# A change to a kernel

A Trainium2 kernel in raw Bass. Each change is traced through the code before it is run; then its result is given, and at the end why.

## The inputs

From the reference program:

~~~python
kernel_name = 'mk_dlrm_tower_d1_rec_r8_8b0d45'
~~~

The reference program's inputs, by name, type and shape:

~~~text
dense_ctx: float32 [2048, 16]
ids: int32 [2048, 39]
tbl_0: float32 [12500, 64]
tbl_1: float32 [125000, 64]
tbl_2: float32 [1000, 64]
tbl_3: float32 [1250, 64]
tbl_4: float32 [125000, 64]
tbl_5: float32 [1000, 64]
tbl_6: float32 [125000, 64]
tbl_7: float32 [1000, 64]
tbl_8: float32 [1000, 64]
tbl_9: float32 [1250, 64]
tbl_10: float32 [1250, 64]
tbl_11: float32 [12500, 64]
tbl_12: float32 [1000, 64]
tbl_13: float32 [12500, 64]
tbl_14: float32 [1000, 64]
tbl_15: float32 [1250, 64]
tbl_16: float32 [1250, 64]
tbl_17: float32 [1250, 64]
tbl_18: float32 [1250, 64]
tbl_19: float32 [1000, 64]
tbl_20: float32 [1000, 64]
tbl_21: float32 [12500, 64]
tbl_22: float32 [1000, 64]
tbl_23: float32 [1000, 64]
tbl_24: float32 [1250, 64]
tbl_25: float32 [12500, 64]
tbl_26: float32 [12500, 64]
tbl_27: float32 [1250, 64]
tbl_28: float32 [1000, 64]
tbl_29: float32 [1000, 64]
tbl_30: float32 [1000, 64]
tbl_31: float32 [12500, 64]
tbl_32: float32 [1000, 64]
tbl_33: float32 [1250, 64]
tbl_34: float32 [1250, 64]
tbl_35: float32 [1000, 64]
tbl_36: float32 [1250, 64]
tbl_37: float32 [1000, 64]
tbl_38: float32 [1000, 64]
W_top1: float32 [272, 512]
b_top1: float32 [512]
W_top2: float32 [512, 256]
b_top2: float32 [256]
W_top3: float32 [256, 1]
L0_rec_p_weight: float32 [4096, 256]
~~~

## The kernel

This version passes the check below. Lines that stand in the diff are not repeated here, as marked.

~~~python
import concourse.bass as bass
from concourse import mybir
from contextlib import ExitStack
BATCH = 2048
EMB = 64
OUTER = 256
HID1 = 512
HID2 = 256
DENSE = 16
P = 128
TILES = BATCH // P
CHUNK_TILES = 4
CHUNKS = TILES // CHUNK_TILES
# ... lines 14 to 45 stand in the diff
    ACT = mybir.ActivationFunctionType
    AX = mybir.AxisListType
    FIELDS = len(tables)
# ... lines 49 to 55 stand in the diff
        def ps(name, shape):
            return ctx.enter_context(nc.psum_tensor(name, shape, fp32))
        def sem(name):
# ... lines 59 to 75 stand in the diff
        z_sb = late[:, 0:2 * CB].rearrange("p (m b) -> p m b", m=2)
        h1_sb = late[:, 2 * CB:6 * CB].rearrange("p (m b) -> p m b", m=4)
        h2_sb = late[:, 6 * CB:8 * CB].rearrange("p (m b) -> p m b", m=2)
        w1_sb = sb("w1_sb", [P, OUTER // P, HID1], fp32)
        w1d_sb = sb("w1d_sb", [DENSE, HID1], fp32)
        w2_sb = sb("w2_sb", [P, HID1 // P, HID2], fp32)
        w3_sb = sb("w3_sb", [P, HID2 // P], fp32)
        b1_sb = sb("b1_sb", [P, HID1 // P], fp32)
        b2_sb = sb("b2_sb", [P, HID2 // P], fp32)
        dense_sb = sb("dense_sb", [P, TILES, DENSE], fp32)
        dense_t = sb("dense_t", [DENSE, TILES * P], fp32)
        hot_sum = sb("hot_sum", [P, CHUNK_TILES, EMB], fp32)
# ... lines 88 to 119 stand in the diff
        pair_w_ready = sem("pair_w_ready")
        hot_summed = sem("hot_summed")
        slot_free = sem("slot_free")
        s_ready = sem("s_ready")
        rep_done = sem("rep_done")
        rep_copied = sem("rep_copied")
        rot_done = sem("rot_done")
        prod_ready = sem("prod_ready")
        prod_used = sem("prod_used")
        z_copied = sem("z_copied")
        h1_done = sem("h1_done")
        h1_ready = sem("h1_ready")
        h2_done = sem("h2_done")
# ... lines 133 to 179 stand in the diff
            sp.wait_ge(out_landed, 16)
        @block.gpsimd
        def _(pool):
            with pool.Fori(0, CHUNKS // 2) as pair:
                for u in range(2 * CHUNK_TILES):
                    pool.wait_ge(index_landed[u], (pair + 1) * 16)
                    pool.wait_ge(slot_free, pair * (2 * CHUNK_TILES) + u + 1)
                    pool.sem_inc(tiles_begun, 1)
                    for g, f in enumerate(cold):
                        nc.gpsimd.indirect_dma_start(
                            out=gathered[:, u, g, :], out_offset=None, in_=tables[f],
                            in_offset=bass.IndirectOffsetOnAxis(ap=index[:, u, f:f + 1], axis=0),
# ... lines 192 to 197 stand in the diff
            with nc.allow_non_contiguous_dma(reason="a few hundred single elements"):
# ... lines 199 to 396 stand in the diff
                    for m in range(2):
                        last = nc.tensor.matmul(z_ps[:, m, :], wa[0:rows, k, m * P:(m + 1) * P],
                                                prod[0:rows, k % PRODS, :], start=k == 0, stop=k == PAIR_TILES - 1)
# ... lines 400 to 426 stand in the diff
def kernel(**inputs):
    import numpy as np
    import concourse.bacc as bacc
    from concourse.bass_utils import run_bass_kernel_spmd
    arrays = {f"in_{name}": np.ascontiguousarray(inputs[name]) for name in _INS}
    arrays["in_eye"] = np.eye(P, dtype=np.float32)
    lane = np.arange(P)[:, None]
    arrays["in_row_of"] = np.concatenate(
        [lane * j + np.arange(j)[None, :] for j in (SMALL_J, MID_J)], axis=1).astype(np.float32)
    nc = bacc.Bacc("TRN2", target_bir_lowering=False, num_devices=1)
    ap = {name: nc.dram_tensor(name, a.shape, mybir.dt.from_np(a.dtype), kind="ExternalInput").ap()
          for name, a in arrays.items()}
    y = nc.dram_tensor("y", (BATCH, 1), mybir.dt.float32, kind="ExternalOutput").ap()
    tower(nc, ap["in_dense_ctx"], ap["in_ids"], [ap[f"in_{t}"] for t in _TABLES], ap["in_W_top1"], ap["in_b_top1"],
          ap["in_W_top2"], ap["in_b_top2"], ap["in_W_top3"], ap["in_L0_rec_p_weight"], ap["in_eye"], ap["in_row_of"], y)
    return run_bass_kernel_spmd(nc, [arrays], core_ids=[0]).results[0]["y"]
~~~

## The check

Each version is built for the chip and then run in the instruction-level simulator with its race detector on. The run must end, and the outputs must be finite and agree with the reference within bounds. A version can fail by a data race, a semaphore race, a deadlock, NaN or inf, wrong values, a read of memory that it has not written, or a refusal by the build. The simulator fills memory that was never written with NaN and refuses most reads of bytes that still belong to an earlier tile.

## Change 1, to the kernel above

~~~diff
--- before.py
+++ after.py
@@ -14,32 +14,25 @@
 CB = CHUNK_TILES * P
 ROWS_P = 125
 SMALL_J, MID_J = 8, 10
-N_SMALL, N_MID = 16, 4
+N_SMALL, N_MID = 16, 2
 N_HOT = N_SMALL + N_MID
+HALF = N_SMALL // 2
+SEGMENTS = [(0, HALF, SMALL_J), (HALF, HALF, SMALL_J), (N_SMALL, N_MID, MID_J)]
 KT_CHUNK = N_SMALL * SMALL_J + N_MID * MID_J
+BUILT = [sum(n * j for _, n, j in SEGMENTS[:g]) for g in range(len(SEGMENTS))]
 PARTS = 3
 SLOTS = MID_J
 AHEAD = SMALL_J
-STAGES = 4
 ROTS = EMB // 2
 PAIR_TILES = ROTS // 2 + 1
 TURN = ROTS // 2
+WRAP = EMB - 2 * TURN + 1
 PRODS = 3
 def split_tables(rows):
     small = [f for f, r in enumerate(rows) if r == SMALL_J * ROWS_P][:N_SMALL]
     mid = [f for f, r in enumerate(rows) if r == MID_J * ROWS_P][:N_MID]
     hot = small + mid
     return hot, [f for f in range(len(rows)) if f not in hot]
-def pair_pieces(d0):
-    cut = [0] + ([TURN] if d0 == 0 else []) + [EMB - d0 - TURN + 1]
-    out = [(a, b - a, [(0, TURN, 0)]) for a, b in zip(cut, cut[1:])]
-    for i in range(cut[-1], min(EMB, EMB - d0)):
-        n = EMB - d0 - i
-        out.append((i, 1, [(0, n, 0), (n, TURN - n, EMB)]))
-    if d0:
-        out.append((EMB - d0, d0, [(0, TURN, EMB)]))
-    return out
-PIECES = {TURN: pair_pieces(TURN), 0: pair_pieces(0)}
 def tower(nc, dense_ctx, ids, tables, w1, b1, w2, b2, w3, w_pair, eye, row_of, out):
     fp32, bf16, fp16, i32 = mybir.dt.float32, mybir.dt.bfloat16, mybir.dt.float16, mybir.dt.int32
     ALU = mybir.AluOpType
@@ -49,7 +42,8 @@
     hot, cold = split_tables([t.shape[0] for t in tables])
     COLD = len(cold)
     J = [SMALL_J] * N_SMALL + [MID_J] * N_MID
-    KT0 = [sum(J[:n]) for n in range(N_HOT)]
+    ids_rows = nc.dram_tensor("ids_rows", (CHUNKS, N_HOT, CB), fp16)
+    around = nc.dram_tensor("around", (2, EMB - WRAP, 2 * TURN, OUTER), fp32)
     with ExitStack() as ctx:
         def sb(name, shape, dt):
             return ctx.enter_context(nc.sbuf_tensor(name, shape, dt))
@@ -59,17 +53,20 @@
             return ctx.enter_context(nc.semaphore(name))
         ids_sb = sb("ids_sb", [P, TILES, FIELDS], i32)
         index = sb("index", [P, 2 * CHUNK_TILES, FIELDS], i32)
-        ids_hot = sb("ids_hot", [P, CHUNKS * N_HOT + 2, CHUNK_TILES], fp16)
+        ids_hot = sb("ids_hot", [P, TILES, N_HOT], fp16)
+        ids_bc = sb("ids_bc", [P, N_HOT * CB], fp16)
         eye_sb = sb("eye_sb", [P, P], fp32)
         eye_h = sb("eye_h", [P, P], fp16)
         row_sb = sb("row_sb", [P, SMALL_J + MID_J], fp32)
-        stage = sb("stage", [P, STAGES, MID_J * EMB], fp32)
-        rest = sb("rest", [P, 2, MID_J * EMB], fp32)
-        parts = sb("parts", [P, KT_CHUNK, PARTS, EMB], bf16)
-        parts_flat = parts[:, :, :, :].rearrange("p k s e -> p (k s e)")
+        early = sb("early", [P, 4 * MID_J * EMB], fp32)
+        stage = early[:, 0:2 * MID_J * EMB].rearrange("p (h x) -> p h x", h=2)
+        rest = early[:, 2 * MID_J * EMB:].rearrange("p (h x) -> p h x", h=2)
+        prod = early[:, 0:PRODS * CB].rearrange("p (k b) -> p k b", k=PRODS)
+        s_rep = early[:, PRODS * CB:(PRODS + 1) * CB]
+        parts = sb("parts", [P, KT_CHUNK * PARTS * EMB], bf16)
         gathered = sb("gathered", [P, 2 * CHUNK_TILES, COLD, EMB], fp32)
-        ids_bc = sb("ids_bc", [P, 2, CB], fp16)
         onehot = sb("onehot", [P, SLOTS, CB], bf16)
+        ids_t = sb("ids_t", [N_HOT, TILES * P], fp16)
         wa = sb("wa", [P, PAIR_TILES, OUTER], fp32)
         late = sb("late", [P, PAIR_TILES * OUTER], fp32)
         wb = late[:, :].rearrange("p (k o) -> p k o", k=PAIR_TILES)
@@ -88,32 +85,32 @@
         cold_sum = sb("cold_sum", [P, CHUNK_TILES, EMB], fp32)
         s_ext = sb("s_ext", [P, CHUNK_TILES, 3, EMB], fp32)
         s_row = s_ext[:, :, :, :].rearrange("p t c e -> p t (c e)")
-        s_rep = sb("s_rep", [P, CB], fp32)
-        prod = sb("prod", [P, PRODS, CB], fp32)
         y_sb = sb("y_sb", [P, TILES], fp32)
-        acc_ps = ps("acc_ps", [P, 2, 512])
-        bc_ps = ps("bc_ps", [P, 2, 512])
+        acc_ps = ps("acc_ps", [P, 4, 512])
         rot_ps = ps("rot_ps", [P, 2, 512])
         z_ps = ps("z_ps", [P, 2, 512])
         ids_landed = sem("ids_landed")
         index_landed = [sem(f"index_landed{i}") for i in range(2 * CHUNK_TILES)]
         const_landed = sem("const_landed")
-        table_landed = [sem(f"table_landed{i}") for i in range(STAGES)]
+        table_landed = [sem(f"table_landed{i}") for i in range(2)]
         weight_landed = sem("weight_landed")
+        around_landed = sem("around_landed")
         pair_w_landed = sem("pair_w_landed")
         tile_landed = [sem(f"tile_landed{i}") for i in range(2 * CHUNK_TILES)]
         tiles_begun = sem("tiles_begun")
         out_landed = sem("out_landed")
         ids_hot_ready = sem("ids_hot_ready")
         eye_h_ready = sem("eye_h_ready")
+        ids_tr = sem("ids_tr")
+        ids_t_ready = sem("ids_t_ready")
+        ids_stored = sem("ids_stored")
+        ids_bc_landed = [sem(f"ids_bc_landed{i}") for i in range(2)]
         hi_ready = sem("hi_ready")
         rest_ready = sem("rest_ready")
         mid_ready = sem("mid_ready")
         lo_ready = sem("lo_ready")
         dense_tr = sem("dense_tr")
         dense_ready = sem("dense_ready")
-        bc_done = sem("bc_done")
-        bc_copied = sem("bc_copied")
         hot_ready = sem("hot_ready")
         hot_free = sem("hot_free")
         wb_cleared = sem("wb_cleared")
@@ -133,47 +130,60 @@
         h2_ready = sem("h2_ready")
         y_done = sem("y_done")
         y_copied = sem("y_copied")
-        PAIR_LOADS = 2 * (1 + sum(len(runs) for d in PIECES for _, _, runs in PIECES[d])) - 1
         COPIES = [[CHUNK_TILES * EMB, P], [0, 3], [1, EMB]]
+        PAIR_LOADS = 2 * (2 * 3 + 1)
         block = ctx.enter_context(nc.Block())
+        def segment_pairs(eng, g):
+            first, n, j = SEGMENTS[g]
+            return eng.Fori(0, n // 2), first, j
         @block.sync
         def _(sp):
-            ids_t = ids.rearrange("(p t) f -> p t f", p=P)
-            for u in range(2):
-                sp.dma_start(index[:, u, :], ids_t[:, u, :]).then_inc(index_landed[u], 16)
-            sp.dma_start(ids_sb[:, :, :], ids.rearrange("(p t) f -> p t f", p=P)).then_inc(ids_landed, 16)
+            ids_tiles = ids.rearrange("(p t) f -> p t f", p=P)
+            sp.dma_start(index[:, 0, :], ids_tiles[:, 0, :]).then_inc(index_landed[0], 16)
+            sp.dma_start(ids_sb[:, :, :], ids_tiles).then_inc(ids_landed, 16)
             sp.dma_start(eye_sb[:, :], eye).then_inc(const_landed, 16)
             sp.dma_start(row_sb[:, :], row_of).then_inc(const_landed, 16)
+            sp.dma_start(index[:, 1, :], ids_tiles[:, 1, :]).then_inc(index_landed[1], 16)
+            def load_table(n):
+                sp.dma_start(stage[0:ROWS_P, n % 2, 0:J[n] * EMB],
+                             tables[hot[n]].rearrange("(p j) e -> p (j e)", j=J[n])).then_inc(table_landed[n % 2], 16)
+            load_table(0)
+            load_table(1)
             sp.dma_start(dense_sb[:, :, :], dense_ctx.rearrange("(p t) f -> p t f", p=P)).then_inc(const_landed, 16)
             for u in range(2, 2 * CHUNK_TILES):
-                sp.dma_start(index[:, u, :], ids_t[:, u, :]).then_inc(index_landed[u], 16)
-            for n, f in enumerate(hot):
-                if n >= STAGES:
-                    sp.wait_ge(lo_ready, n - STAGES + 1)
-                sp.dma_start(stage[0:ROWS_P, n % STAGES, 0:J[n] * EMB],
-                             tables[f].rearrange("(p j) e -> p (j e)", j=J[n])).then_inc(table_landed[n % STAGES], 16)
+                sp.dma_start(index[:, u, :], ids_tiles[:, u, :]).then_inc(index_landed[u], 16)
+            steps = [(EMB, 1), (1, EMB)]
+            for a, (step_i, step_j) in enumerate(steps):
+                for half, j in enumerate((EMB - TURN, 0)):
+                    src = bass.AP(w_pair.tensor, (WRAP * step_i + j * step_j) * OUTER,
+                                  [[step_i * OUTER, EMB - WRAP], [step_j * OUTER, TURN], [1, OUTER]])
+                    sp.dma_start(around[a, :, half * TURN:(half + 1) * TURN, :], src).then_inc(around_landed, 16)
+            for n in range(2, N_HOT):
+                sp.wait_ge(rest_ready, n - 1)
+                load_table(n)
             sp.wait_ge(wb_cleared, 1)
-            def load_pairs(at, i, n, d, k, n_k, wrap):
-                j = i + d + k - wrap
-                for dst, base, step_i, step_k in ((wa, EMB * i + j, EMB + 1, 1), (wb, EMB * j + i, EMB + 1, EMB)):
-                    src = bass.AP(w_pair.tensor, base * OUTER, [[step_i * OUTER, n], [step_k * OUTER, n_k], [1, OUTER]])
-                    if dst is wb and d == 0 and k == 0:
-                        if n_k > 1:
-                            src = bass.AP(w_pair.tensor, (base + EMB) * OUTER,
-                                          [[step_i * OUTER, n], [step_k * OUTER, n_k - 1], [1, OUTER]])
-                            sp.dma_start(dst[at:at + n, 1:n_k, :], src).then_inc(pair_w_landed, 16)
-                    else:
-                        sp.dma_start(dst[at:at + n, k:k + n_k, :], src).then_inc(pair_w_landed, 16)
-            for at0, d in ((0, TURN), (EMB, 0)):
-                for i, n, runs in PIECES[d]:
-                    at = at0 + (i - (TURN if at0 else 0)) % EMB
-                    for k, n_k, wrap in runs:
-                        load_pairs(at, i, n, d, k, n_k, wrap)
-            load_pairs(0, 0, ROTS, TURN, TURN, 1, 0)
+            for a, (dst, (step_i, step_j)) in enumerate(zip((wa, wb), steps)):
+                for at, i, n, j, k0 in (
+                    (0, 0, WRAP, TURN, 0),
+                    (EMB - TURN, EMB - TURN, TURN, 0, 0),
+                    (EMB, TURN, WRAP, TURN, a),
+                    (P - TURN, 0, TURN, 0, a),
+                ):
+                    src = bass.AP(w_pair.tensor, (i * step_i + (j + k0) * step_j) * OUTER,
+                                  [[(step_i + step_j) * OUTER, n], [step_j * OUTER, TURN - k0], [1, OUTER]])
+                    sp.dma_start(dst[at:at + n, k0:TURN, :], src).then_inc(pair_w_landed, 16)
+                src = bass.AP(w_pair.tensor, ROTS * step_j * OUTER, [[(step_i + step_j) * OUTER, ROTS], [1, OUTER]])
+                sp.dma_start(dst[0:ROTS, TURN, :], src).then_inc(pair_w_landed, 16)
+            sp.wait_ge(around_landed, 16 * 4)
+            for a, dst in enumerate((wa, wb)):
+                for at, i, j, k0 in ((WRAP, WRAP, WRAP + TURN, 0), (EMB + WRAP, WRAP + TURN, WRAP + TURN, a)):
+                    src = bass.AP(around, ((a * (EMB - WRAP) + i - WRAP) * 2 * TURN + j + k0 - (EMB - TURN)) * OUTER,
+                                  [[(2 * TURN + 1) * OUTER, TURN - 1], [OUTER, TURN - k0], [1, OUTER]])
+                    sp.dma_start(dst[at:at + TURN - 1, k0:TURN, :], src).then_inc(pair_w_landed, 16)
             with sp.Fori(1, CHUNKS // 2) as pair:
                 for u in range(2 * CHUNK_TILES):
                     sp.wait_ge(tile_landed[u], pair * (16 * COLD))
-                    sp.dma_start(index[:, u, :], ids_t[:, bass.ds(pair * (2 * CHUNK_TILES) + u, 1), :]
+                    sp.dma_start(index[:, u, :], ids_tiles[:, bass.ds(pair * (2 * CHUNK_TILES) + u, 1), :]
                                  .rearrange("p t f -> p (t f)")).then_inc(index_landed[u], 16)
             sp.wait_ge(y_copied, CHUNKS)
             sp.dma_start(out.rearrange("(p t) o -> p (t o)", p=P), y_sb[:, :]).then_inc(out_landed, 16)
@@ -192,6 +202,39 @@
                         ).then_inc(tile_landed[u], 16)
         @block.scalar
         def _(act):
+            act.wait_ge(ids_tr, 1)
+            nc.scalar.activation(ids_t[:, :], z_ps[0:N_HOT, :, :].rearrange("p m b -> p (m b)").bitcast(fp16),
+                                 ACT.Copy).then_inc(ids_t_ready, 1)
+            act.wait_ge(ids_t_ready, 1)
+            act.dma_start(ids_rows[:, :, :].rearrange("c n b -> n c b"),
+                          ids_t[:, :].rearrange("n (c b) -> n c b", b=CB)).then_inc(ids_stored, 16)
+            def load_ids(c, part):
+                first, n = ((0, HALF), (HALF, N_HOT - HALF))[part]
+                if c:
+                    act.wait_ge(hot_ready, (c - 1) * KT_CHUNK + (BUILT[1], KT_CHUNK)[part])
+                src = bass.AP(ids_rows, (c * N_HOT + first) * CB, [[0, P], [1, n * CB]])
+                act.dma_start(ids_bc[:, first * CB:(first + n) * CB], src).then_inc(ids_bc_landed[part], 16)
+            def part_of(kt, j, s):
+                return parts[0:ROWS_P, bass.ds(kt * (PARTS * EMB), j * PARTS * EMB)]\
+                    .rearrange("p (j s e) -> p j s e", s=PARTS, e=EMB)[:, :, s, :]
+            def split(g):
+                loop, first, j = segment_pairs(act, g)
+                with loop as m:
+                    for h in range(2):
+                        kt = m * (2 * j) + (BUILT[g] + h * j)
+                        act.wait_ge(table_landed[h], m * 16 + (first // 2 + 1) * 16)
+                        nc.scalar.activation(part_of(kt, j, 0), stage[0:ROWS_P, h, 0:j * EMB]
+                                             .rearrange("p (j e) -> p j e", e=EMB), ACT.Copy).then_inc(hi_ready, 1)
+                        act.wait_ge(rest_ready, m * 2 + (first + h + 1))
+                        nc.scalar.activation(part_of(kt, j, 1), rest[0:ROWS_P, h, 0:j * EMB]
+                                             .rearrange("p (j e) -> p j e", e=EMB), ACT.Copy).then_inc(mid_ready, 1)
+            act.wait_ge(ids_stored, 16)
+            load_ids(0, 0)
+            load_ids(0, 1)
+            split(0)
+            load_ids(1, 0)
+            for g in (1, 2):
+                split(g)
             act.dma_start(w1_sb[:, :, :], w1[0:OUTER, :].rearrange("(k p) m -> p k m", p=P)).then_inc(weight_landed, 16)
             act.dma_start(w1d_sb[:, :], w1[OUTER:OUTER + DENSE, :]).then_inc(weight_landed, 16)
             act.dma_start(w2_sb[:, :, :], w2.rearrange("(k p) m -> p k m", p=P)).then_inc(weight_landed, 16)
@@ -199,198 +242,212 @@
                 act.dma_start(w3_sb[:, :], w3.rearrange("(k p) o -> p (k o)", p=P)).then_inc(weight_landed, 16)
                 act.dma_start(b1_sb[:, :], b1.rearrange("(k p) -> p k", p=P)).then_inc(weight_landed, 16)
                 act.dma_start(b2_sb[:, :], b2.rearrange("(k p) -> p k", p=P)).then_inc(weight_landed, 16)
-            def high(n):
-                act.wait_ge(table_landed[n % STAGES], 16 * (n // STAGES + 1))
-                nc.scalar.activation(
-                    parts[0:ROWS_P, KT0[n]:KT0[n] + J[n], 0, :],
-                    stage[0:ROWS_P, n % STAGES, 0:J[n] * EMB].rearrange("p (j e) -> p j e", e=EMB),
-                    ACT.Copy).then_inc(hi_ready, 1)
-            def middle(n):
-                act.wait_ge(rest_ready, n + 1)
-                nc.scalar.activation(
-                    parts[0:ROWS_P, KT0[n]:KT0[n] + J[n], 1, :],
-                    rest[0:ROWS_P, n % 2, 0:J[n] * EMB].rearrange("p (j e) -> p j e", e=EMB),
-                    ACT.Copy).then_inc(mid_ready, 1)
-            high(0)
-            for n in range(N_HOT):
-                if n + 1 < N_HOT:
-                    high(n + 1)
-                middle(n)
             for c in range(CHUNKS):
                 act.wait_ge(dense_tr, c + 1)
-                nc.scalar.activation(dense_t[:, c * CB:(c + 1) * CB], bc_ps[0:DENSE, c % 2, :], ACT.Copy)\
+                nc.scalar.activation(dense_t[:, c * CB:(c + 1) * CB], z_ps[0:DENSE, c % 2, :], ACT.Copy)\
                     .then_inc(dense_ready, 1)
-            def copy_ids(table, h, built):
-                act.wait_ge(bc_done, table + 1)
-                if built is not None:
-                    act.wait_ge(hot_ready, built)
-                nc.scalar.activation(ids_bc[:, h, :], bc_ps[:, h, :], ACT.Copy).then_inc(bc_copied, 1)
-            copy_ids(0, 0, None)
-            copy_ids(1, 1, None)
+            load_ids(1, 1)
+            def hidden1(c):
+                for m in range(4):
+                    act.wait_ge(h1_done, 4 * c + m + 1)
+                    nc.scalar.activation(h1_sb[:, m, :], z_ps[:, m % 2, :], ACT.Relu, bias=b1_sb[:, m:m + 1])\
+                        .then_inc(h1_ready, 1)
+            def hidden2(c):
+                for m in range(2):
+                    act.wait_ge(h2_done, 2 * c + m + 1)
+                    nc.scalar.activation(h2_sb[:, m, :], z_ps[:, m, :], ACT.Relu, bias=b2_sb[:, m:m + 1])\
+                        .then_inc(h2_ready, 1)
+            def output(c):
+                act.wait_ge(y_done, c + 1)
+                nc.scalar.activation(y_sb[:, c * CHUNK_TILES:(c + 1) * CHUNK_TILES],
+                                     acc_ps[:, 2 * ((c + 1) % 2), 0:CHUNK_TILES], ACT.Copy).then_inc(y_copied, 1)
             act.wait_ge(weight_landed, 16 * 6)
-            with act.Fori(0, CHUNKS) as c:
-                with act.Fori(0, N_SMALL // 2) as m:
-                    for h in range(2):
-                        copy_ids(c * N_HOT + m * 2 + (h + 2), h, c * KT_CHUNK + m * (2 * SMALL_J) + (h + 1) * SMALL_J)
-                with act.Fori(0, N_MID // 2) as m:
-                    for h in range(2):
-                        copy_ids(c * N_HOT + m * 2 + (N_SMALL + h + 2), h,
-                                 c * KT_CHUNK + m * (2 * MID_J) + (N_SMALL * SMALL_J + (h + 1) * MID_J))
+            for c in range(CHUNKS):
+                if c + 2 < CHUNKS:
+                    load_ids(c + 2, 0)
+                    load_ids(c + 2, 1)
+                if c:
+                    hidden1(c - 1)
                 act.wait_ge(rep_done, c + 1)
-                act.wait_ge(prod_ready, c * PAIR_TILES)
                 nc.scalar.activation(s_rep[0:EMB, :], rot_ps[0:EMB, 1, :], ACT.Copy)
                 act.wait_ge(rot_done, c * PAIR_TILES + 1)
                 nc.scalar.activation(s_rep[EMB:P, :], rot_ps[EMB:P, 0, :], ACT.Copy).then_inc(rep_copied, 1)
-                act.wait_ge(prod_used, c * PAIR_TILES + (PAIR_TILES + PRODS))
+                if c:
+                    hidden2(c - 1)
+                    output(c - 1)
+                act.wait_ge(prod_used, (c + 1) * PAIR_TILES)
                 for m in range(2):
                     nc.scalar.activation(z_sb[:, m, :], z_ps[:, m, :], ACT.Copy).then_inc(z_copied, 1)
-                for m in range(4):
-                    act.wait_ge(h1_done, 4 * c + m + 1)
-                    src = rot_ps[:, m, :] if m < 2 else z_ps[:, m - 2, :]
-                    nc.scalar.activation(h1_sb[:, m, :], src, ACT.Relu, bias=b1_sb[:, m:m + 1]).then_inc(h1_ready, 1)
-                for m in range(2):
-                    act.wait_ge(h2_done, 2 * c + m + 1)
-                    nc.scalar.activation(h2_sb[:, m, :], rot_ps[:, m, :], ACT.Relu, bias=b2_sb[:, m:m + 1])\
-                        .then_inc(h2_ready, 1)
-                act.wait_ge(y_done, c + 1)
-                nc.scalar.activation(y_sb[:, bass.ds(c * CHUNK_TILES, CHUNK_TILES)], z_ps[:, 0, 0:CHUNK_TILES],
-                                     ACT.Copy).then_inc(y_copied, 1)
+            hidden1(CHUNKS - 1)
+            hidden2(CHUNKS - 1)
+            output(CHUNKS - 1)
         @block.vector
         def _(dve):
             dve.sem_inc(slot_free, 2 * CHUNK_TILES)
-            nc.vector.memset(ids_hot[:, CHUNKS * N_HOT:, :], 0.0)
             nc.vector.memset(wb[EMB:P, 0, :], 0.0).then_inc(wb_cleared, 1)
             dve.wait_ge(ids_landed, 16)
             for n, f in enumerate(hot):
-                last = nc.vector.tensor_copy(
-                    ids_hot[:, 0:CHUNKS * N_HOT, :].rearrange("p (c n) t -> p c n t", n=N_HOT)[:, :, n, :],
-                    ids_sb[:, :, f].rearrange("p (c t) -> p c t", t=CHUNK_TILES))
+                last = nc.vector.tensor_copy(ids_hot[:, :, n], ids_sb[:, :, f])
             last.then_inc(ids_hot_ready, 1)
             dve.wait_ge(const_landed, 16 * 3)
             nc.vector.tensor_copy(eye_h[:, :], eye_sb[:, :]).then_inc(eye_h_ready, 1)
-            for n in range(N_HOT):
-                j, st, r = J[n], stage[0:ROWS_P, n % STAGES, 0:J[n] * EMB], rest[0:ROWS_P, n % 2, 0:J[n] * EMB]
-                st = st.rearrange("p (j e) -> p j e", e=EMB)
-                r = r.rearrange("p (j e) -> p j e", e=EMB)
-                dve.wait_ge(hi_ready, n + 1)
-                nc.vector.tensor_tensor(r, st, parts[0:ROWS_P, KT0[n]:KT0[n] + j, 0, :], ALU.subtract)\
-                    .then_inc(rest_ready, 1)
-                dve.wait_ge(rest_ready, n + 1)
-                dve.wait_ge(mid_ready, n + 1)
-                nc.vector.tensor_tensor(parts[0:ROWS_P, KT0[n]:KT0[n] + j, 2, :], r,
-                                        parts[0:ROWS_P, KT0[n]:KT0[n] + j, 1, :], ALU.subtract).then_inc(lo_ready, 1)
-            def build(table, tile, h, j_count, row0):
-                dve.wait_ge(bc_copied, table + 1)
-                for j in range(j_count):
-                    dve.wait_ge(hot_free, tile + j + 1)
-                    nc.vector.tensor_scalar(onehot[0:ROWS_P, j, :], ids_bc[0:ROWS_P, h, :],
-                                            row_sb[0:ROWS_P, row0 + j:row0 + j + 1], None,
-                                            ALU.is_equal).then_inc(hot_ready, 1)
-            with dve.Fori(0, CHUNKS // 2) as pair:
-                for q in range(2):
-                    c = pair * 2 + q
-                    with dve.Fori(0, N_SMALL // 2) as m:
+            def remainders(g, m, h, j, first):
+                n, kt = m * 2 + (first + h + 1), m * (2 * j) + (BUILT[g] + h * j)
+                whole = parts[0:ROWS_P, bass.ds(kt * (PARTS * EMB), j * PARTS * EMB)]\
+                    .rearrange("p (j s e) -> p j s e", s=PARTS, e=EMB)
+                st = stage[0:ROWS_P, h, 0:j * EMB].rearrange("p (j e) -> p j e", e=EMB)
+                r = rest[0:ROWS_P, h, 0:j * EMB].rearrange("p (j e) -> p j e", e=EMB)
+                dve.wait_ge(hi_ready, n)
+                nc.vector.tensor_tensor(r, st, whole[:, :, 0, :], ALU.subtract).then_inc(rest_ready, 1)
+                dve.wait_ge(rest_ready, n)
+                dve.wait_ge(mid_ready, n)
+                nc.vector.tensor_tensor(whole[:, :, 2, :], r, whole[:, :, 1, :], ALU.subtract).then_inc(lo_ready, 1)
+            def build(c):
+                for g in range(len(SEGMENTS)):
+                    loop, first, j_count = segment_pairs(dve, g)
+                    if g < 2:
+                        dve.wait_ge(ids_bc_landed[g], 16 * (c + 1))
+                    with loop as m:
                         for h in range(2):
-                            build(c * N_HOT + m * 2 + h, c * KT_CHUNK + m * (2 * SMALL_J) + h * SMALL_J, h, SMALL_J, 0)
-                    with dve.Fori(0, N_MID // 2) as m:
-                        for h in range(2):
-                            build(c * N_HOT + N_SMALL + m * 2 + h,
-                                  c * KT_CHUNK + N_SMALL * SMALL_J + m * (2 * MID_J) + h * MID_J, h, MID_J, SMALL_J)
-                    if q == 0:
-                        with dve.If(pair < 1):
-                            dve.wait_ge(pair_w_landed, 16 * PAIR_LOADS)
-                            nc.vector.tensor_tensor(wa[:, 0:PAIR_TILES - 1, :], wa[:, 0:PAIR_TILES - 1, :],
-                                                    wb[:, 0:PAIR_TILES - 1, :], ALU.add)
-                            nc.vector.tensor_tensor(wa[0:ROTS, PAIR_TILES - 1, :], wa[0:ROTS, PAIR_TILES - 1, :],
-                                                    wb[0:ROTS, PAIR_TILES - 1, :], ALU.add).then_inc(pair_w_ready, 1)
-                    dve.wait_ge(hot_free, (c + 1) * KT_CHUNK + AHEAD)
-                    for b in range(2):
-                        last = nc.vector.tensor_reduce(
-                            hot_sum[:, 2 * b:2 * b + 2, :],
-                            acc_ps[:, b, 0:2 * PARTS * EMB].rearrange("p (t s e) -> p t e s", t=2, s=PARTS), AX.X, ALU.add)
-                    last.then_inc(hot_summed, 1)
-                    for u in range(CHUNK_TILES):
-                        slot = q * CHUNK_TILES + u
-                        dve.wait_ge(tile_landed[slot], (pair + 1) * (16 * COLD))
-                        nc.vector.tensor_reduce(cold_sum[:, u, :], gathered[:, slot, :, :].rearrange("p g e -> p e g"),
-                                                AX.X, ALU.add).then_inc(slot_free, 1)
-                        dve.wait_ge(slot_free, c * CHUNK_TILES + (2 * CHUNK_TILES + u + 1))
-                        dve.wait_ge(hot_summed, c + 1)
-                        nc.vector.tensor_tensor(s_ext[:, u, :, :], bass.AP(cold_sum, u * EMB, COPIES),
-                                                bass.AP(hot_sum, u * EMB, COPIES), ALU.add).then_inc(s_ready, 1)
-                    dve.wait_ge(rep_copied, c + 1)
-                    for k in range(PAIR_TILES):
-                        rows = P if k < PAIR_TILES - 1 else ROTS
-                        dve.wait_ge(rot_done, c * PAIR_TILES + k + 1)
-                        dve.wait_ge(prod_used, c * PAIR_TILES + k + 1)
-                        nc.vector.tensor_tensor(prod[0:rows, k % PRODS, :], rot_ps[0:rows, k % 2, :],
-                                                s_rep[0:rows, :], ALU.mult).then_inc(prod_ready, 1)
+                            if c == 0:
+                                remainders(g, m, h, j_count, first)
+                            for j in range(j_count):
+                                dve.wait_ge(hot_free, m * (2 * j_count) + (c * KT_CHUNK + BUILT[g] + h * j_count + j + 1))
+                                nc.vector.tensor_scalar(
+                                    onehot[0:ROWS_P, j, :],
+                                    ids_bc[0:ROWS_P, bass.ds(m * (2 * CB) + (first + h) * CB, CB)],
+                                    row_sb[0:ROWS_P, (j_count - SMALL_J) * SMALL_J // 2 + j:
+                                           (j_count - SMALL_J) * SMALL_J // 2 + j + 1],
+                                    None, ALU.is_equal).then_inc(hot_ready, 1)
+            def sums(c):
+                dve.wait_ge(hot_free, (c + 1) * KT_CHUNK + AHEAD)
+                for b in range(2):
+                    last = nc.vector.tensor_reduce(
+                        hot_sum[:, 2 * b:2 * b + 2, :],
+                        acc_ps[:, 2 * (c % 2) + b, 0:2 * PARTS * EMB].rearrange("p (t s e) -> p t e s", t=2, s=PARTS),
+                        AX.X, ALU.add)
+                last.then_inc(hot_summed, 1)
+                for u in range(CHUNK_TILES):
+                    slot = c % 2 * CHUNK_TILES + u
+                    dve.wait_ge(tile_landed[slot], (c // 2 + 1) * 16 * COLD)
+                    nc.vector.tensor_reduce(cold_sum[:, u, :], gathered[:, slot, :, :].rearrange("p g e -> p e g"),
+                                            AX.X, ALU.add).then_inc(slot_free, 1)
+                    dve.wait_ge(slot_free, c * CHUNK_TILES + 2 * CHUNK_TILES + u + 1)
+                    dve.wait_ge(hot_summed, c + 1)
+                    nc.vector.tensor_tensor(s_ext[:, u, :, :], bass.AP(cold_sum, u * EMB, COPIES),
+                                            bass.AP(hot_sum, u * EMB, COPIES), ALU.add).then_inc(s_ready, 1)
+            def products(c):
+                dve.wait_ge(rep_copied, c + 1)
+                for k in range(PAIR_TILES):
+                    rows = P if k < PAIR_TILES - 1 else ROTS
+                    dve.wait_ge(rot_done, c * PAIR_TILES + k + 1)
+                    if c * PAIR_TILES + k >= PRODS:
+                        dve.wait_ge(prod_used, c * PAIR_TILES + k + 1 - PRODS)
+                    nc.vector.tensor_tensor(prod[0:rows, k % PRODS, :], rot_ps[0:rows, k % 2, :],
+                                            s_rep[0:rows, :], ALU.mult).then_inc(prod_ready, 1)
+            build(0)
+            for c in range(CHUNKS):
+                if c + 1 < CHUNKS:
+                    build(c + 1)
+                if c == 0:
+                    dve.wait_ge(pair_w_landed, 16 * PAIR_LOADS)
+                    nc.vector.tensor_tensor(wa[:, 0:TURN, :], wa[:, 0:TURN, :], wb[:, 0:TURN, :], ALU.add)
+                    nc.vector.tensor_tensor(wa[0:ROTS, TURN, :], wa[0:ROTS, TURN, :], wb[0:ROTS, TURN, :], ALU.add)\
+                        .then_inc(pair_w_ready, 1)
+                sums(c)
+                products(c)
         @block.tensor
         def _(pe):
             pe.sem_inc(hot_free, AHEAD)
-            pe.sem_inc(prod_used, PRODS)
-            pe.wait_ge(const_landed, 16 * 3)
+            pe.wait_ge(ids_hot_ready, 1)
+            pe.wait_ge(eye_h_ready, 1)
+            ids_ps = z_ps[0:N_HOT, :, :].rearrange("p m b -> p (m b)").bitcast(fp16)
+            for t in range(TILES):
+                last = nc.tensor.transpose(ids_ps[:, t * P:(t + 1) * P], ids_hot[:, t, :], eye_h[:, :])
+            last.then_inc(ids_tr, 1)
+            pe.wait_ge(ids_t_ready, 1)
             for c in range(CHUNKS):
                 if c >= 2:
                     pe.wait_ge(dense_ready, c - 1)
                 for u in range(CHUNK_TILES):
-                    last = nc.tensor.transpose(bc_ps[0:DENSE, c % 2, u * P:(u + 1) * P],
+                    last = nc.tensor.transpose(z_ps[0:DENSE, c % 2, u * P:(u + 1) * P],
                                                dense_sb[:, c * CHUNK_TILES + u, :], eye_sb[:, :])
                 last.then_inc(dense_tr, 1)
-            pe.wait_ge(dense_ready, CHUNKS)
-            pe.wait_ge(ids_hot_ready, 1)
-            pe.wait_ge(eye_h_ready, 1)
-            def spread(table, h):
+            def look_up(c):
+                for g in range(len(SEGMENTS)):
+                    first, n, j_count = SEGMENTS[g]
+                    def pair_of_tables(m, begin):
+                        for h in range(2):
+                            if c == 0:
+                                pe.wait_ge(lo_ready, m * 2 + (first + h + 1))
+                            for j in range(j_count):
+                                kt = m * (2 * j_count) + (BUILT[g] + h * j_count + j)
+                                pe.wait_ge(hot_ready, kt + (c * KT_CHUNK + 1))
+                                for u in range(CHUNK_TILES):
+                                    at = (u % 2) * PARTS * EMB
+                                    last = nc.tensor.matmul(
+                                        acc_ps[:, 2 * (c % 2) + u // 2, at:at + PARTS * EMB],
+                                        onehot[0:ROWS_P, j, u * P:(u + 1) * P],
+                                        parts[0:ROWS_P, bass.ds(kt * (PARTS * EMB), PARTS * EMB)],
+                                        start=begin and h == 0 and j == 0 and u % 2 == 0, stop=False,
+                                        skip_group_check=True)
+                                last.then_inc(hot_free, 1)
+                    if g == 0:
+                        pair_of_tables(0, True)
+                    with pe.Fori(1 if g == 0 else 0, n // 2) as m:
+                        pair_of_tables(m, False)
+            def rotate(bank, turn, rows, signal):
                 for u in range(CHUNK_TILES):
-                    idx = ids_hot[:, :, :].rearrange("p n t -> p (n t)")[:, bass.ds(table * CHUNK_TILES + u, 1)]
-                    last = nc.tensor.matmul(bc_ps[:, h, u * P:(u + 1) * P], idx.to_broadcast([P, P]), eye_h[:, :],
-                                            start=True, stop=True)
-                last.then_inc(bc_done, 1)
-            spread(0, 0)
-            spread(1, 1)
-            pe.wait_ge(lo_ready, N_HOT)
-            def look_up(tile, kt, j_count, first):
-                for j in range(j_count):
-                    pe.wait_ge(hot_ready, tile + j + 1)
-                    for u in range(CHUNK_TILES):
-                        at = (u % 2) * PARTS * EMB
-                        last = nc.tensor.matmul(
-                            acc_ps[:, u // 2, at:at + PARTS * EMB], onehot[0:ROWS_P, j, u * P:(u + 1) * P],
-                            parts_flat[0:ROWS_P, bass.ds((kt + j) * (PARTS * EMB), PARTS * EMB)],
-                            start=first and j == 0 and u % 2 == 0, stop=False, skip_group_check=True)
-                    last.then_inc(hot_free, 1)
-            with pe.Fori(0, CHUNKS) as c:
-                pe.wait_ge(s_ready, c * CHUNK_TILES)
-                for h in range(2):
-                    pe.wait_ge(bc_copied, c * N_HOT + h + 1)
-                    spread(c * N_HOT + h + 2, h)
-                    look_up(c * KT_CHUNK + h * SMALL_J, h * SMALL_J, SMALL_J, h == 0)
-                with pe.Fori(1, N_SMALL // 2) as m:
-                    for h in range(2):
-                        pe.wait_ge(bc_copied, c * N_HOT + m * 2 + h + 1)
-                        spread(c * N_HOT + m * 2 + h + 2, h)
-                        look_up(c * KT_CHUNK + m * (2 * SMALL_J) + h * SMALL_J, m * (2 * SMALL_J) + h * SMALL_J, SMALL_J, False)
-                with pe.Fori(0, N_MID // 2) as m:
-                    for h in range(2):
-                        pe.wait_ge(bc_copied, c * N_HOT + N_SMALL + m * 2 + h + 1)
-                        spread(c * N_HOT + N_SMALL + m * 2 + h + 2, h)
-                        kt = N_SMALL * SMALL_J + m * (2 * MID_J) + h * MID_J
-                        look_up(c * KT_CHUNK + kt, kt, MID_J, False)
-                def rotate(bank, turn, rows, signal):
-                    for u in range(CHUNK_TILES):
-                        last = nc.tensor.transpose(rot_ps[0:rows, bank, u * P:(u + 1) * P],
-                                                   s_row[:, u, turn:turn + rows], eye_sb[:, :])
-                    last.then_inc(signal, 1)
-                def rotate_tile(k):
-                    rotate(k % 2, TURN + k, P if k < PAIR_TILES - 1 else ROTS, rot_done)
+                    last = nc.tensor.transpose(rot_ps[0:rows, bank, u * P:(u + 1) * P],
+                                               s_row[:, u, turn:turn + rows], eye_sb[:, :])
+                last.then_inc(signal, 1)
+            def rotate_tile(k):
+                rotate(k % 2, TURN + k, P if k < PAIR_TILES - 1 else ROTS, rot_done)
+            def hidden1(c):
+                for m in range(4):
+                    pe.wait_ge(z_copied, 2 * c + 2)
+                    if m >= 2:
+                        pe.wait_ge(h1_ready, 4 * c + m - 1)
+                    nc.tensor.matmul(z_ps[:, m % 2, :], w1d_sb[:, m * P:(m + 1) * P], dense_t[:, c * CB:(c + 1) * CB],
+                                     start=True, stop=False)
+                    for k in range(2):
+                        last = nc.tensor.matmul(z_ps[:, m % 2, :], w1_sb[:, k, m * P:(m + 1) * P], z_sb[:, k, :],
+                                                start=False, stop=k == 1)
+                    last.then_inc(h1_done, 1)
+            def hidden2(c):
+                for m in range(2):
+                    for k in range(4):
+                        pe.wait_ge(h1_ready, 4 * c + max(k + 1, 3 + m))
+                        last = nc.tensor.matmul(z_ps[:, m, :], w2_sb[:, k, m * P:(m + 1) * P], h1_sb[:, k, :],
+                                                start=k == 0, stop=k == 3)
+                    last.then_inc(h2_done, 1)
+            def output(c):
+                pe.wait_ge(h2_ready, 2 * c + 2)
+                for u in range(CHUNK_TILES):
+                    for k in range(2):
+                        last = nc.tensor.matmul(acc_ps[:, 2 * ((c + 1) % 2), u:u + 1], h2_sb[:, k, u * P:(u + 1) * P],
+                                                w3_sb[:, k:k + 1], start=k == 0, stop=k == 1)
+                last.then_inc(y_done, 1)
+            look_up(0)
+            for c in range(CHUNKS):
+                if c + 1 < CHUNKS:
+                    if c >= 2:
+                        pe.wait_ge(y_copied, c - 1)
+                    look_up(c + 1)
+                if c:
+                    hidden1(c - 1)
                 pe.wait_ge(s_ready, (c + 1) * CHUNK_TILES)
-                pe.wait_ge(h2_ready, 2 * c)
                 rotate(1, 0, P, rep_done)
                 rotate_tile(0)
+                if c:
+                    hidden2(c - 1)
                 pe.wait_ge(rep_copied, c + 1)
                 rotate_tile(1)
-                pe.wait_ge(y_copied, c)
-                pe.wait_ge(pair_w_ready, 1)
+                if c:
+                    output(c - 1)
+                else:
+                    pe.wait_ge(dense_ready, CHUNKS)
+                    pe.wait_ge(pair_w_ready, 1)
                 for k in range(PAIR_TILES):
                     rows = P if k < PAIR_TILES - 1 else ROTS
                     pe.wait_ge(prod_ready, c * PAIR_TILES + k + 1)
@@ -400,27 +457,9 @@
                     last.then_inc(prod_used, 1)
                     if k + 2 < PAIR_TILES:
                         rotate_tile(k + 2)
-                for m in range(4):
-                    dst = rot_ps[:, m, :] if m < 2 else z_ps[:, m - 2, :]
-                    nc.tensor.matmul(dst, w1d_sb[:, m * P:(m + 1) * P], dense_t[:, bass.ds(c * CB, CB)],
-                                     start=True, stop=False)
-                    for k in range(2):
-                        pe.wait_ge(z_copied, 2 * c + 2)
-                        last = nc.tensor.matmul(dst, w1_sb[:, k, m * P:(m + 1) * P], z_sb[:, k, :],
-                                                start=False, stop=k == 1)
-                    last.then_inc(h1_done, 1)
-                for m in range(2):
-                    for k in range(4):
-                        pe.wait_ge(h1_ready, 4 * c + k + 1)
-                        last = nc.tensor.matmul(rot_ps[:, m, :], w2_sb[:, k, m * P:(m + 1) * P], h1_sb[:, k, :],
-                                                start=k == 0, stop=k == 3)
-                    last.then_inc(h2_done, 1)
-                pe.wait_ge(h2_ready, 2 * c + 2)
-                for u in range(CHUNK_TILES):
-                    for k in range(2):
-                        last = nc.tensor.matmul(z_ps[:, 0, u:u + 1], h2_sb[:, k, u * P:(u + 1) * P], w3_sb[:, k:k + 1],
-                                                start=k == 0, stop=k == 1)
-                last.then_inc(y_done, 1)
+            hidden1(CHUNKS - 1)
+            hidden2(CHUNKS - 1)
+            output(CHUNKS - 1)
 _FIELDS = 39
 _TABLES = [f"tbl_{f}" for f in range(_FIELDS)]
 _INS = ["dense_ctx", "ids"] + _TABLES + ["W_top1", "b_top1", "W_top2", "b_top2", "W_top3", "L0_rec_p_weight"]
~~~

### Trace

1. Hunks in order.
- Constants: N_MID 4→2, N_HOT 18, SEGMENTS (0,8,8), (8,8,8), (16,2,10), KT_CHUNK 148, BUILT [0,64,128], WRAP 1. STAGES and PIECES go.
- DRAM tensors `ids_rows` and `around` are added.
- SBUF: `ids_hot` reshaped, `ids_bc` widened, `early` overlays stage, rest, prod and s_rep, `parts` is flat, `ids_t` is added.
- PSUM: acc_ps 4 banks, bc_ps removed, rot_ps 2, z_ps 2. table_landed has 2 semaphores; ids_tr, ids_t_ready, ids_stored, ids_bc_landed and around_landed are new; bc_done and bc_copied go.
- SP: new order of loads, table loads gated by rest_ready, pair loads partly through `around`.
- ACT: id copy, store and broadcast; split of tables in three segments; dense copies moved behind them; chunk loop unrolled and the tower delayed by one chunk.
- DVE: remainders are moved inside build(0); sums and products follow the next build.
- PE: id transposes, dense transposes into z_ps, look_up one chunk ahead, tower matmuls in z_ps and acc_ps.

2. Space. Bytes per partition: ids_sb 2496, index 1248, ids_hot 576, ids_bc 18432, eyes and rows 840, early 10240, parts 148·384 = 56832, gathered 8·21·256 = 43008, onehot 10240, ids_t 4096, wa and late 34816, w1 4096, w1d 2048, w2 4096, small weights 32, dense_sb 1024, dense_t 8192, sums 2048, s_ext 3072, y 64. The total is 207496, against about 212992 usable. PSUM is 4+2+2 = 8 banks. Both fit.

3. Do the id transposes have legal operands? `ids_ps` is z_ps viewed as 2048 fp16 on 18 partitions. Each output is 128 fp16 = 256 bytes, so tiles 0..7 fill bank 0 and 8..15 fill bank 1, with none straddling. Input, identity and output are all fp16, unit step and even, which the Trainium skill's page on PSUM allows for a 2-byte transpose. Ids stay below 1250 and are exact in fp16. PE's wait on const_landed is gone, but DVE makes eye_h only after `dve.wait_ge(const_landed, 16 * 3)`, so `pe.wait_ge(eye_h_ready, 1)` carries eye_sb and dense_sb as well.

4. Id broadcast. ACT waits ids_tr, copies, and `act.wait_ge(ids_t_ready, 1)` precedes the store; `act.wait_ge(ids_stored, 16)` precedes load_ids. The store puts column (c b) at row c,n; the load reads (c·18+first)·512 for 8 or 10 tables. DVE waits ids_bc_landed[0] for segment 0 and [1] for segment 1, and part 1 also holds tables 16 and 17. Reload of part 0 for c=1 waits for hot_ready ≥ 64, exactly the end of segment 0 of chunk 0. Addresses and ordering agree.

5. Table staging. Table n reuses stage[n%2] after rest_ready ≥ n-1: table 2 waits for 1, table 17 waits for 16. The rest subtraction is the last reader of stage. ACT waits 16·(m+first//2+1): table 0 for 16, table 8 for 80 (its fifth on that parity), table 17 for 144. No count is off, and each load on a parity starts after the previous one was consumed.

6. Overlay. prod takes early[0:1536], s_rep early[1536:2048], over stage and rest. The DVE writes prod after build(0) and build(1), whose `hot_free` waits are met by PE increments that follow PE's `lo_ready` waits, so all remainders are behind it, with ACT's reads covered by the hi_ready and mid_ready waits. ACT writes s_rep after rep_done, which PE reaches only after every lo_ready of chunk 0. This overlay is ordered.

7. Moved dense copies: can PE and ACT both progress? PE runs, before any look-up:
`for c in range(CHUNKS): if c >= 2: pe.wait_ge(dense_ready, c - 1)`.
CHUNKS is 16/4 = 4. c=0 writes z_ps bank 0 and c=1 writes bank 1; dense_tr becomes 2. At c=2 PE waits for dense_ready ≥ 1. `look_up(0)` stands after this loop.

8. Who increments dense_ready? Only ACT's `nc.scalar.activation(dense_t[:, c * CB:(c + 1) * CB], z_ps[0:DENSE, c % 2, :], ACT.Copy).then_inc(dense_ready, 1)`. In ACT's stream this comes after split(0), load_ids(1, 0), split(1), split(2) and the weight DMAs. So ACT must finish all three splits while PE stands at c=2.

9. Can ACT finish split(0) without PE? split waits for `rest_ready, m * 2 + (first + h + 1)`, incremented by DVE in remainders. DVE's build(0), m=0:
- h=0: remainders of table 0, rest_ready 1, lo_ready 1. Then j=0..7 wait for hot_free ≥ 1..8. PE's `pe.sem_inc(hot_free, AHEAD)` gave 8, so all eight pass; hot_ready is 8.
- h=1: remainders of table 1, rest_ready 2, lo_ready 2. Then j=0 waits for hot_free ≥ 0+0+0+8+0+1 = 9. The value is 8.
Further hot_free increments come only from `last.then_inc(hot_free, 1)` in look_up. PE has not reached it. DVE stops.

10. ACT meanwhile: table 0 hi and mid, table 1 hi and mid, then m=1, h=0. Table 2 was loaded after rest_ready ≥ 1, so hi for table 2 runs (hi_ready 3). Then ACT waits for rest_ready ≥ 3; it is 2, and DVE is stopped ahead of remainders for table 2. SP loads table 3 (needs 2) and stops at table 4 (needs 3).

11. The cycle is closed: PE waits for dense_ready from ACT, ACT waits for rest_ready from DVE, DVE waits for hot_free from PE. Does another path break it? Even if split(0) finished, load_ids(1, 0) would need hot_ready ≥ 64, which also needs PE's look-ups. In the previous form PE waited for ACT's dense copies, which stood behind the splits, and the splits did not depend on one-hot tiles; putting remainders inside build(0) created the dependence.

12. Remaining places, briefly. BUILT offsets in look_up and build agree: last tile m=0, h=1, j=9 in segment 2 is 128+10+9 = 147. `around` holds columns (32+x) mod 64 for i=1..63, and its four loads are waited for in full. Pair loads per side are 4+1+2 = 7, and 14 matches PAIR_LOADS. Tower waits for chunk c-1 use z_copied 2c and h1_ready before reuse of banks. None of these can be reached before the stop, apart from the early DMA loads.

13. Weighing. No race or illegal operand was found on the path up to the stop. The stop depends on no timing: hot_free is 8 where 9 is needed, rest_ready is 2 where 3 is needed, dense_ready is 0 where 1 is needed. The forecast is that the run never ends, with PE, ACT and DVE in a wait cycle during the setup of chunk 0.

Verdict before the run: it deadlocks (chance of passing: 3 in 100).

### Result

The version deadlocked.

~~~text
DeadlockException: Deadlock detected!
simulate(): machine quiescent with 21 timeline(s) still parked — deadlock:
  Core 0: DVE waits for PE, PE waits for ACT, ACT waits for DVE.
  The program has branches, so an instruction said to be still to come may never run.
  Core 0: DVE is stuck at I-5710 (FusedRegOps, just before kernel.py:316): hot_free (Sem139) is 8 and must be >= 9. PE I-2312 (Matmult, kernel.py:388) would add 1, but comes 12 instructions after I-2298, where PE is stuck; 271 more instructions would add to it.
  Core 0: PE 
~~~

## Trying a fix

Steps 7 to 11 found it: the message's `hot_free` 8 against 9 is step 9's count, and DVE waits for PE, PE for ACT, ACT for DVE is step 11's ring. The PE line is cut. ACT must copy the dense tiles before its splits, freeing PE for `look_up(0)`.

~~~diff
--- before.py
+++ after.py
@@ -229,4 +229,8 @@
                         nc.scalar.activation(part_of(kt, j, 1), rest[0:ROWS_P, h, 0:j * EMB]
                                              .rearrange("p (j e) -> p j e", e=EMB), ACT.Copy).then_inc(mid_ready, 1)
+            for c in range(CHUNKS):
+                act.wait_ge(dense_tr, c + 1)
+                nc.scalar.activation(dense_t[:, c * CB:(c + 1) * CB], z_ps[0:DENSE, c % 2, :], ACT.Copy)\
+                    .then_inc(dense_ready, 1)
             act.wait_ge(ids_stored, 16)
             load_ids(0, 0)
@@ -243,8 +247,4 @@
                 act.dma_start(b1_sb[:, :], b1.rearrange("(k p) -> p k", p=P)).then_inc(weight_landed, 16)
                 act.dma_start(b2_sb[:, :], b2.rearrange("(k p) -> p k", p=P)).then_inc(weight_landed, 16)
-            for c in range(CHUNKS):
-                act.wait_ge(dense_tr, c + 1)
-                nc.scalar.activation(dense_t[:, c * CB:(c + 1) * CB], z_ps[0:DENSE, c % 2, :], ACT.Copy)\
-                    .then_inc(dense_ready, 1)
             load_ids(1, 1)
             def hidden1(c):
~~~

The dense exchange now needs only PE, ACT and landed constants, so PE reaches `look_up(0)` and `hot_free` rises to 9. Later `load_ids` waits name tiles DVE can build by then. Counts and space stay unchanged. Recounted, TURN is 16 and WRAP 33, and the 14 pair loads cover the weights. The remaining risk is code never yet reached, chiefly output matmuls in `acc_ps` after look-ups with `stop=False`. A pass is likely. Chance of passing: 85 in 100.

The patched version passed the check.

The pass confirms the cure and clears the later code, `acc_ps` outputs included, in the simulator (not on a chip). It gives up the placing of dense copies behind the splits, which the change had kept from the version before; `load_ids(0, 0)` now queues behind the dense copies. Two words overreach. "ACT must copy": PE's dense transposes could instead follow `look_up(0)`. "needs only PE, ACT and landed constants": PE first waits for DVE's `ids_hot_ready` and `eye_h_ready`.

## Why change 1 failed

The rule comes from the code: each engine's stream is in order, so an increment that stands behind a stopped wait cannot release the wait that holds it. Before the change DVE's remainder loop ran over all tables without `hot_free`, so ACT's splits could finish before any look-up. A chip would hang as well; the Trainium skill's page on debugging hangs lists an unsatisfiable set of semaphore waits as a cause (not run).

The trace in hindsight. The forecast was right. Steps 7 to 11 decided it: the PE position, the sole source of `dense_ready`, the missing slot credit, and ACT's need for `rest_ready` 3. The values `rest_ready` 2 and `dense_ready` 0 stand in no printed line of the message, but follow from the code. These details are false, and none bears on the stop. Steps 1 and 7 call the dense copies moved, but they stood behind the splits before the change too; what moved is the splits, ahead of the weight DMAs. Step 1 gives WRAP as 1, but it is 33. Step 12 therefore misdescribes `around`: it holds columns (48+x) mod 64, x from 0 to 31, for i=33..63. The patched version's pass settles in the simulator what steps 2 to 6 and 12 weighed: space, id transposes, broadcast, staging, overlay and pair loads. The patch alters none of their counts or addresses; it only queues the broadcast and the splits behind the dense copies.

To carry over. When per-table preparation is merged into a loop throttled by a consumer's semaphore, check that everything the consumer waits for before its first release can be reached with only the initial credit (here 8 slots, one table).
